# A change to a kernel

A Trainium2 kernel in raw Bass. Each change is traced through the code before it is run; then its result is given, and at the end why.

## The inputs

From the reference program:

~~~python
kernel_name = 'mk_decoder_preln_d1_seqx_r8_3b52e6'
~~~

The reference program's inputs, by name, type and shape:

~~~text
x: float32 [16, 64, 256]
ctx_512: float32 [16, 64, 64]
L0_attn_wq_codes: float32 [256, 2048]
L0_attn_wq_scales: float32 [8, 2048]
L0_attn_bq: float32 [2048]
L0_attn_wk_codes: float32 [256, 2048]
L0_attn_wk_scales: float32 [8, 2048]
L0_attn_bk: float32 [2048]
L0_attn_wv_codes: float32 [256, 2048]
L0_attn_wv_scales: float32 [8, 2048]
L0_attn_bv: float32 [2048]
L0_attn_wo_codes: float32 [2048, 256]
L0_attn_wo_scales: float32 [64, 256]
L0_attn_bo: float32 [256]
L0_xattn_Wq: float32 [2048, 256]
L0_xattn_w_kc_q: float32 [16, 128, 192]
L0_xattn_w_kc_kv: float32 [16, 128, 64]
L0_xattn_W_qr: float32 [16, 192, 64]
L0_xattn_W_kr: float32 [16, 64, 64]
L0_xattn_Wo: float32 [256, 2048]
L0_ffn_Wg: float32 [16, 256]
L0_ffn_W1: float32 [16, 176, 256]
L0_ffn_W3: float32 [16, 176, 256]
L0_ffn_W2: float32 [16, 256, 176]
L0_ffn_Ws1: float32 [352, 256]
L0_ffn_Ws3: float32 [352, 256]
L0_ffn_Ws2: float32 [256, 352]
~~~

## The kernel

This version passes the check below. Parts that the changes do not touch are left out, as marked.

~~~python
from contextlib import ExitStack
import concourse.bass as bass
from concourse import mybir
F = mybir.dt.float32
R = mybir.dt.float32r
ALU = mybir.AluOpType
ACT = mybir.ActivationFunctionType
AX = mybir.AxisListType.X
NT = 8
NH = 16
NU = 18
INV_SQRT_D = 128.0 ** -0.5
class Lane:
    def __init__(self, eng, sem):
        self.eng, self.sem, self.n, self.seen = eng, sem, 0, {}
    def after(self, *events):
        for e in events:
            if e is None:
                continue
            who, sem, v = e
            if self.seen.get(who, 0) < v:
                self.eng.wait_ge(sem, v)
                self.seen[who] = v
        return self.eng
    def mark(self, ins):
        self.n += 1
        ins.then_inc(self.sem, 1)
        return (self.sem.name, self.sem, self.n)
class Bank:
    def __init__(self, ap):
        self.ap, self.read = ap, ()
class Ring:
    def __init__(self, items):
        self.items, self.i = items, 0
    def take(self):
        x = self.items[self.i % len(self.items)]
        self.i += 1
        return x
def program(nc, x, codes, scl, woc, wos, bq, bk, bv, bo, tabs, cks, tri, kvc, wqr, wkr, kckv, wot, wqx,
            kcq, wg, w13, w2, out):
    with ExitStack() as ctx:
        def sem(name):
            return ctx.enter_context(nc.semaphore(name))
        pe = Lane(nc.tensor, sem("s_pe"))
        ac = Lane(nc.scalar, sem("s_act"))
        dv = Lane(nc.vector, sem("s_dve"))
        po = Lane(nc.gpsimd, sem("s_pool"))
        sp = Lane(nc.sync, sem("s_sp"))
        def at(name, offset, shape, dt=F):
            return nc.alloc_sbuf_tensor_at(name, shape, dt, offset=offset)
        dma_sems = {}
        def load(lane, key, dst, src, *free):
            if key not in dma_sems:
                dma_sems[key] = [sem("d_" + key), 0]
            s = dma_sems[key]
            lane.after(*free)
            lane.eng.dma_start(dst, src).then_inc(s[0], 16)
            s[1] += 16
            return ("d_" + key, s[0], s[1])
        ofs = [(nc.sbuf_base + 31) // 32 * 32]
        def keep(name, shape, dt=F):
            n = 4
            for d in shape[1:]:
                n *= d
            n = (n + 31) // 32 * 32
            t = at(name, ofs[0], shape, dt)
            ofs[0] += n
            return t
# ... lines 69 to 91 left out
        MF = ofs[0]
        raw = [at(f"raw{i}", MF + 12288 * i, [128, 2, 3, 512]) for i in range(2)]
        Mb = at("Mb", MF, [128, 32, 128])
        Fb = at("Fb", MF + 16384, [128, 8, 256])
        R1 = MF + 24576
        W = at("W", R1, [128, 2, 3, 2048], R)
        Ah = at("Ah", R1, [128, 2, 2, 1536], R)
        Al = at("Al", R1 + 24576, [128, 2, 2, 1536], R)
        w2r = [at(f"w2r{i}", R1 + 3072 * i, [128, 3, 256]) for i in range(2)]
        w2h = [at(f"w2h{i}", R1 + 6144 + 3072 * i, [128, 3, 256], R) for i in range(2)]
        w2l = [at(f"w2l{i}", R1 + 12288 + 3072 * i, [128, 3, 256], R) for i in range(2)]
        sl = [at(f"sl{i}", R1 + 18432 + 1408 * i, [128, 2, 176]) for i in range(2)]
        gg = [at(f"gg{i}", R1 + 21248 + 1536 * i, [128, 384]) for i in range(2)]
        gTh = [at(f"gTh{i}", R1 + 24320 + 1536 * i, [128, 384], R) for i in range(2)]
        gTl = [at(f"gTl{i}", R1 + 27392 + 1536 * i, [128, 384], R) for i in range(2)]
        GB = R1 + 30464
        lgT = at("lgT", GB, [128, 512])
        c1 = at("c1", GB + 5120, [128, 1024])
        c2 = at("c2", GB + 9216, [128, 1024])
        lg = at("lg", GB + 13312, [128, 64])
        sc = at("sc", GB + 13568, [128, 64])
        mk = at("mk", GB + 13824, [128, 64])
        mk2 = at("mk2", GB + 14080, [128, 64])
        gm = at("gm", GB + 14336, [128, 16])
        gr = at("gr", GB + 14400, [128, 16])
        g4 = at("g4", GB + 14464, [128, 4])
        gs = at("gs", GB + 14528, [128, 16])
        comb = at("comb", GB + 14592, [128, NT, 16])
        assert GB + 15104 <= R1 + 49152
        R2 = R1 + 49152
        wo = at("wo", R2, [128, NH, 256], R)
        S2 = R2 + 16384
        sclB = at("sclB", S2, [128, 2, 3, 512])
        wor = at("wor", S2 + 12288, [128, 4, 256])
        wob = at("wob", S2 + 16384, [128, 4, 256])
        Mq = at("Mq", S2, [128, 32, 128])
        Mk = at("Mk", S2 + 16384, [128, 8, 128])
        Fk = at("Fk", S2, [128, NH, 64])
        Fo = at("Fo", S2 + 4096, [128, NH, 256])
        Aq = [at(f"Aq{i}", S2 + 7168 * i, [128, 4, 256]) for i in range(2)]
        Akc = [at(f"Akc{i}", S2 + 7168 * i + 4096, [128, 4, 192]) for i in range(2)]
        wgr = at("wgr", R2 + 33280, [128, 2, 128])
        wgh = at("wgh", R2 + 34304, [128, 2, 128], R)
        wgl = at("wgl", R2 + 35328, [128, 2, 128], R)
# ... lines 136 to 142 left out
        V = at("V", R3 + 16384, [128, 4, 512])
        Pb = at("Pb", R3 + 24576, [128, 16, 128])
        PT = [at(f"PT{i}", R3 + 32768 + 2048 * i, [128, 512]) for i in range(2)]
# ... lines 146 to 150 left out
        PX = at("PX", R3 + 36864, [128, 2, 8, 64])
        CT = at("CT", R3 + 40960, [128, 8, 128])
        kvr = at("kvr", R3 + 32768, [128, 16, 64])
        kvt = at("kvt", R3 + 36864, [128, 16, 64])
        kvu = sm[:, :].rearrange("p (b d) -> p b d", d=64)
        assert R3 + 45056 <= nc.sbuf_usable_end
        psum = nc.alloc_psum_tensor("psum", [128, 4096], F)
        banks = [Bank(psum[:, 512 * i:512 * i + 512]) for i in range(8)]
        ring = Ring([banks[i] for i in (0, 1, 4, 5)])
        SB = Bank(psum[:, 1024:2048])
        def b3(t2, c):
            return t2.rearrange("p (a c) -> p a c", c=c)
        def f32(ap):
            return ap.bitcast(F)
# ... lines 165 to 174 left out
        def load_w(hq, raw_free, scl_free, wo_free):
            e_scl[hq] = []
            for a, b in (((0, 2), (2, 3)) if hq == 0 else ((0, 3),)):
                ev = load(sp, f"raw{hq % 2}_{a}", raw[hq % 2][:, :, a:b, :], codes[hq][:, :, a:b, :], raw_free)
                for k in range(4):
                    es = load(sp, f"scl_{a}", sclB[32 * k:32 * k + 32, :, a:b, :],
                              scl[hq, k][:, a:b, :].partition_broadcast(32), scl_free)
                e_scl[hq].append((a, b, ev, es))
                if a == 0 and hq == 0:
                    e_x.append(load(sp, "x1", xs[:, 4:8, :], x[:, 4:8, :]))
            load(sp, "wor", wor[:, :, :], woc[hq], wo_free)
# ... lines 186 to 199 left out
        def weights(hq):
            for a, b, ev, es in e_scl[hq]:
                dv.after(ev, es)
                e_w[hq] = dv.mark(dv.eng.tensor_tensor(
                    W[:, :, a:b, 512 * hq:512 * hq + 512], raw[hq % 2][:, :, a:b, :], sclB[:, :, a:b, :], ALU.mult))
                if a == 0:
                    e_wqk[hq] = e_w[hq]
            dv.after(e_wor[hq])
            e_wo[hq] = dv.mark(dv.eng.tensor_tensor(wo[:, 4 * hq:4 * hq + 4, :], wor[:, :, :], wob[:, :, :],
                                                    ALU.mult))
        xh_read = [None] * 4
        e_xT = [None] * NT
        e_xh = [None] * NT
        def norm(tiles, ready):
            ev = {}
            for t, r in zip(tiles, ready):
                dv.after(r)
                ev[t] = dv.mark(dv.eng.bn_stats(bst[:, t % 4, 0:6], xs[:, t, :]))
            for t in tiles:
                dv.after(ev[t])
                ev[t] = dv.mark(dv.eng.bn_aggr(bst[:, t % 4, 6:8], bst[:, t % 4, 0:6]))
            for t in tiles:
                dv.after(ev[t])
                ev[t] = dv.mark(dv.eng.tensor_scalar(bst[:, t % 4, 7:8], bst[:, t % 4, 7:8], 1e-5, None, ALU.add))
            for t in tiles:
                po.after(ev[t], e_half)
                ev[t] = po.mark(po.eng.tensor_tensor(rst[:, t % 4:t % 4 + 1], bst[:, t % 4, 7:8], half[:, :],
                                                     ALU.pow))
            for t in tiles:
                i = t % 4
                dv.after(ev[t], xh_read[i])
                e_xh[t] = dv.mark(dv.eng.tensor_scalar(xh[:, i, :], xs[:, t, :], bst[:, i, 6:7], rst[:, i:i + 1],
                                                       ALU.subtract, ALU.mult))
        def norm_turn(t, xT_free=None):
            i = t % 4
            b = ring.take()
            pe.after(e_xh[t], e_id, *b.read)
            pe.eng.transpose(b.ap[:, 0:128], xh[:, i, 0:128], ident[:, :])
            e = pe.mark(pe.eng.transpose(b.ap[:, 128:256], xh[:, i, 128:256], ident[:, :]))
            xh_read[i] = e
            src = b3(b.ap[:, 0:256], 128)
            hi = xTh[:, :, 128 * t:128 * t + 128]
            ac.after(e, xT_free)
            e_hi = ac.mark(ac.eng.activation(hi, src, ACT.Copy))
            dv.after(e_hi)
            e = dv.mark(dv.eng.tensor_tensor(xTl[:, :, 128 * t:128 * t + 128], src, f32(hi), ALU.subtract))
            b.read = (e,)
            e_xT[t] = e
# ... lines 248 to 253 left out
        def project_qk(c):
            g, hq = divmod(c, 4)
            pe.after(e_wqk[hq], *[e_xT[4 * g + i] for i in range(4)])
            for h in range(4):
                for m in range(2):
                    b = ring.take()
                    pe.after(*b.read)
                    n = 0
# ... lines 262 to 267 left out
                    i = 4 * hq + h
                    if m == 0 or h < 3:
                        dst, bias, es = (qT, bqs, e_q) if m == 0 else (kT, bks, e_k)
                        ac.after(e, e_cst, qk_read[0])
                        es[h] = ac.mark(ac.eng.activation(dst[:, h, :], b.ap, ACT.Identity, bias=bias[:, i:i + 1]))
                        b.read = (es[h],)
                    else:
                        dv.after(e, e_cst, qk_read[0])
                        e_k[h] = dv.mark(dv.eng.tensor_scalar(kT[:, h, :], b.ap, bks[:, i:i + 1], None, ALU.add))
                        b.read = (e_k[h],)
                yield
        def project_v(c, tiles=range(4)):
            g, hq = divmod(c, 4)
# ... lines 281 to 301 left out
        e_exp = [None, None]
        def softmax(e_s, scale):
            ev = []
            for n in range(2):
# ... lines 306 to 319 left out
        def inverse_sums(n):
            g = slice(8 * n, 8 * n + 8)
            dv.after(e_exp[n], sm_read[0])
            e = dv.mark(dv.eng.tensor_reduce(sums[:, g], b3(sm[:, 512 * n:512 * n + 512], 64), AX, ALU.add))
            dv.after(e)
            dv.after(dv.mark(dv.eng.reciprocal(rs[:, g], sums[:, g])))
        def run(*parts):
            parts = list(parts)
            while parts:
                parts = [p for p in parts if next(p, parts) is not parts]
# ... lines 330 to 355 left out
        OB = [banks[6], banks[7]]
        def attend(c, more=None):
            g, hq = divmod(c, 4)
            e_pt, e_ot = [None] * 4, [None] * 4
            def turn(i):
                b = ring.take()
                pe.after(e_pb[i // 2], e_id, *b.read)
                for h in range(4):
                    ins = pe.eng.transpose(b.ap[:, 128 * h:128 * h + 128], Pb[:, 4 * i + h, :], ident[:, :])
                e = pe.mark(ins)
                pb_read[0] = e
                ac.after(e, pt_read[i % 2])
                e_pt[i] = ac.mark(ac.eng.activation(PT[i % 2][:, :], b.ap, ACT.Copy))
                b.read = (e_pt[i],)
# ... lines 370 to 384 left out
            def outs(i):
                b = OB[i // 2]
                pe.after(e_ot[i], e_wo[hq], *b.read)
                dst = b.ap[:, 256 * (i % 2):256 * (i % 2) + 256]
                for h in range(4):
                    for n, part in enumerate((OTh, OTl)):
                        ins = pe.eng.matmul(dst, part[i % 2][:, 128 * h:128 * h + 128], wo[:, 4 * hq + h, :],
                                            start=(hq == 0 and h == 0 and n == 0 and i % 2 == 0),
                                            stop=(hq == 3 and h == 3 and n == 1), skip_group_check=True)
                e = pe.mark(ins)
                ot_read[i % 2] = e
                return e
# ... lines 397 to 405 left out
            return e
        def add_rows(g, e_o, bs, also=None):
            out_ = []
            for i in range(4):
                b = bs[i // 2]
                dv.after(e_o, also)
                e = dv.mark(dv.eng.tensor_tensor(xs[:, 4 * g + i, :], b.ap[:, 256 * (i % 2):256 * (i % 2) + 256],
                                                 xs[:, 4 * g + i, :], ALU.add))
                b.read = (e,)
                out_.append(e)
            return out_
        def context():
# ... lines 418 to 432 left out
            for q in range(4):
# ... lines 434 to 437 left out
                ac.after(pe.mark(ins))
                ev = ac.mark(ac.eng.activation(kv1[:, 4 * q:4 * q + 4, :], b3(b.ap, 128), ACT.Copy))
                b.read = (ev,)
            return ev
        def bias_row():
# ... lines 443 to 445 left out
            e = dv.mark(dv.eng.tensor_tensor(bvl[:, :], bvs[:, :], f32(bvh[:, :]), ALU.subtract))
            b = ring.take()
            pe.after(e, *e_wo, *b.read)
            for h in range(NH):
                for n, part in enumerate((bvh, bvl)):
                    ins = pe.eng.matmul(b.ap[:, 0:256], part[:, h:h + 1].to_broadcast([128, 128]), wo[:, h, :],
                                        start=(h == 0 and n == 0), stop=(h == NH - 1 and n == 1))
            dv.after(pe.mark(ins))
            e = dv.mark(dv.eng.tensor_tensor(rowb[:, :], b.ap[:, 0:256], rowb[:, :], ALU.add))
            b.read = (e,)
            po.after(e, *e_xh)
            return po.mark(po.eng.tensor_tensor(xs[:, :, :], xs[:, :, :],
                                                rowb[:, :].unsqueeze(1).to_broadcast([128, NT, 256]), ALU.add))
        def query_key_blocks(free):
            load(sp, "mw", Mq[:, :, :], wqr, free)
            e = load(sp, "mw", Mk[:, :, :], wkr)
            for q in range(8):
                b = ring.take()
                pe.after(e, *b.read)
                for i in range(4):
# ... lines 466 to 469 left out
                ac.after(ep, e_w[2], e_w[3])
                ev = ac.mark(ac.eng.activation(Mb[:, 4 * q:4 * q + 4, :], b3(b.ap, 128), ACT.Copy))
                b.read = (ev,)
            return ep, ev
        def out_blocks(free):
            load(sp, "fw", Fk[:, :, :], kckv, free)
            e = load(sp, "fw", Fo[:, :, :], wot)
            for q in range(4):
                b = ring.take()
                pe.after(e, *b.read)
                for i in range(4):
# ... lines 481 to 485 left out
                ac.after(ep, e_w[3])
                ev = ac.mark(ac.eng.activation(Fb[:, 2 * q:2 * q + 2, :], b3(b.ap, 256), ACT.Copy))
                b.read = (ev,)
            return ep, ev
        e_aw = [None, None]
        def query_weights(free, w_free):
            read = [free, free]
            for q in range(4):
                load(sp, f"aw{q % 2}", Aq[q % 2][:, :, :], wqx[q], read[q % 2])
                e = load(sp, f"aw{q % 2}", Akc[q % 2][:, :, :], kcq[q])
                for i in range(4):
                    h = 4 * q + i
                    b = ring.take()
                    pe.after(e, *b.read)
                    for kt in range(2):
# ... lines 501 to 503 left out
                    for kt in range(2):
                        src = b3(b.ap[:, 192 * kt:192 * kt + 192], 96)
                        ac.after(ep, w_free)
                        ea = ac.mark(ac.eng.activation(Ah[:, kt, :, 96 * h:96 * h + 96], src, ACT.Copy))
                        dv.after(ea)
                    for kt in range(2):
                        src = b3(b.ap[:, 192 * kt:192 * kt + 192], 96)
                        ed = dv.mark(dv.eng.tensor_tensor(Al[:, kt, :, 96 * h:96 * h + 96], src,
                                                          f32(Ah[:, kt, :, 96 * h:96 * h + 96]), ALU.subtract))
                    b.read = (ed,)
                read[q % 2] = ep
                e_aw[:] = ep, ed
                yield
        tt_read = [None] * 4
        rp_read = [None] * 3
        e_rp = [None] * 12
        qp_read = [None, None]
        e_qp = [None, None]
        def rotate(g, j, e_a):
            bl, bh = ring.take(), ring.take()
            for half_, b in ((0, bl), (1, bh)):
                pe.after(e_a, *b.read, *[e_xT[4 * g + i] for i in range(4)])
                n = 0
                for kt in range(2):
                    for w, xp in ((Ah, xTh), (Ah, xTl), (Al, xTh)):
                        ins = pe.eng.matmul(b.ap, w[:, kt, half_, 128 * j:128 * j + 128],
                                            xp[:, kt, 512 * g:512 * g + 512], start=(n == 0), stop=(n == 5))
                        n += 1
                if half_ == 0:
                    e_lo = pe.mark(ins)
                else:
                    e_hi = pe.mark(ins)
            o = rp[j % 3]
            e_t = [None] * 4
            for n, (b, k, e) in enumerate(((bl, 0, e_lo), (bh, 1, e_hi), (bh, 2, e_hi), (bl, 3, e_lo))):
                dv.after(e, e_cst, tt_read[n])
                e_t[n] = dv.mark(dv.eng.tensor_tensor(
                    b3(tt[n][:, :], 64), b3(b.ap, 64),
                    tab[:, j % 3, k, :].unsqueeze(1).to_broadcast([128, 8, 64]), ALU.mult))
            bh.read = (e_t[2],)
            bl.read = (e_t[3],)
# ... lines 545 to 547 left out
            po.after(e_t[3])
            e = po.mark(po.eng.tensor_tensor(o[:, 1, :], tt[2][:, :], tt[3][:, :], ALU.add))
            tt_read[2] = tt_read[3] = e
            e_rp[j] = e
        def latent(g, hp, e_m):
            q, pair = divmod(hp, 2)
            j0 = 3 * q + pair
            b = ring.take()
            pe.after(e_m, e_rp[j0], e_rp[j0 + 1], *b.read)
            n = 0
            for kk in range(2):
                for half_ in range(2):
                    ins = pe.eng.matmul(b.ap, Mb[:, 4 * hp + 2 * kk + half_, :], rp[(j0 + kk) % 3][:, half_, :],
                                        start=(n == 0), stop=(n == 3))
                    n += 1
# ... lines 563 to 565 left out
            ac.after(e, qp_read[g])
            e = ac.mark(ac.eng.activation(qP[g][:, hp, :], b.ap, ACT.Copy))
            b.read = (e,)
            e_qp[g] = e
        px_read = [None]
        e_cp = [None, None]
        ct_read = [None]
        def cross_scores(t, e_kv):
            g, i = divmod(t, 4)
            pe.after(e_qp[g], e_kv, *SB.read)
            for q in range(2):
                for hp in range(8):
                    ins = pe.eng.matmul(SB.ap[64 * q:64 * q + 64, 128 * hp:128 * hp + 128],
                                        qP[g][:, hp, 128 * i + 64 * q:128 * i + 64 * q + 64], kv1[:, 2 * t + q, :],
                                        start=True, stop=True)
            e_s = pe.mark(ins)
            yield from softmax(e_s, 1.0)
            for n in range(2):
                inverse_sums(n)
                m3 = b3(sm[:, 512 * n:512 * n + 512], 64)
                e_cp[n] = dv.mark(dv.eng.tensor_tensor(
                    m3, m3, rs[:, 8 * n:8 * n + 8].unsqueeze(2).to_broadcast([128, 8, 64]), ALU.mult))
        e_px, e_ct = [None, None], [None, None]
        def cross_turn(t):
            for n in range(2):
                b = ring.take()
                pe.after(e_cp[n], *b.read)
                for k in range(4):
                    ins = pe.eng.transpose(b.ap[:, 128 * k:128 * k + 128],
                                           sm[:, 512 * n + 128 * k:512 * n + 128 * k + 128], ident[:, :])
                e = pe.mark(ins)
                sm_read[0] = e
                src = b.ap.rearrange("p (h b s) -> p b h s", b=2, s=64)
                dst = PX[:, :, 4 * n:4 * n + 4, :]
                if n == 0:
                    ac.after(e, px_read[0])
                    e_px[0] = ac.mark(ac.eng.activation(dst, src, ACT.Copy))
                else:
                    dv.after(e, px_read[0])
                    e_px[1] = dv.mark(dv.eng.tensor_copy(dst, src))
                b.read = (e_px[n],)
        def cross_values(t):
            for q in range(2):
                b = ring.take()
                pe.after(*e_px, *b.read)
                e = pe.mark(pe.eng.matmul(b.ap, kv2[:, 2 * t + q, :], PX[:, q, :, :].rearrange("p h s -> p (h s)"),
                                          start=True, stop=True))
                px_read[0] = e
                dst, src = CT[:, :, 64 * q:64 * q + 64], b3(b.ap, 64)
                if q == 0:
                    ac.after(e, ct_read[0])
                    e_ct[q] = ac.mark(ac.eng.activation(dst, src, ACT.Copy))
                else:
                    dv.after(e, ct_read[0])
                    e_ct[q] = dv.mark(dv.eng.tensor_copy(dst, src))
                b.read = (e_ct[q],)
        def cross_out(t, e_f):
            b = ring.take()
            pe.after(*e_ct, e_f, *b.read)
            for hp in range(8):
                ins = pe.eng.matmul(b.ap[:, 0:256], CT[:, hp, :], Fb[:, hp, :], start=(hp == 0), stop=(hp == 7))
            e = pe.mark(ins)
            ct_read[0] = e
            dv.after(e)
            e = dv.mark(dv.eng.tensor_tensor(xs[:, t, :], b.ap[:, 0:256], xs[:, t, :], ALU.add))
            b.read = (e,)
            norm((t,), (e,))
        NP = NU // 2
        G0, G1, NG = (0, 1, 2, 3), (4, 5, 6, 7), 4
        SEGS = [(p, G0) for p in range(NG)] + [(p, G1) for p in reversed(range(NG))]
        SEGS += [(p, G0 + G1) for p in range(NG, NP)]
        SLOT = [q % 2 if q < NG else (q - 1) % 2 for q in range(2 * NG)]
        SLOT += [(2 * NG - 1 + q) % 2 for q in range(NP - NG)]
        NS = len(SEGS)
        e_13r, e_2r, e_13, e_2 = [None] * NS, [None] * NS, [None] * NS, [None] * NS
        read13, read2 = [None] * NS, [None] * NS
        def load13(p, *free):
            e_13r[p] = load(sp, f"w13_{SLOT[p]}", w13r[SLOT[p]][:, :, :], w13[SEGS[p][0]], *free)
        def load2(p, *free):
            e_2r[p] = load(sp, f"w2_{SLOT[p]}", w2r[SLOT[p]][:, :, :], w2[SEGS[p][0]], *free)
        def split(p, read, e_r, raws, his, los, e_out, sub):
            s = SLOT[p]
            older = [read[q] for q in range(p) if SLOT[q] == s][-1:]
            ac.after(e_r[p], e_first, *older)
            e = ac.mark(ac.eng.activation(his[s][:, :, :], raws[s][:, :, :], ACT.Copy))
            sub.after(e)
            e_out[p] = sub.mark(sub.eng.tensor_tensor(los[s][:, :, :], raws[s][:, :, :], f32(his[s][:, :, :]),
                                                      ALU.subtract))
        def split13(p, sub=po):
            split(p, read13, e_13r, w13r, w13h, w13l, e_13, sub)
        def split2(p, sub=po):
            split(p, read2, e_2r, w2r, w2h, w2l, e_2, sub)
        e_comb = [None, None]
        gate_done = [None]
        def route(g, e_g):
            b = ring.take()
            pe.after(e_g, *b.read, *[e_xT[4 * g + i] for i in range(4)])
            n = 0
            for kt in range(2):
                for w, xp in ((wgh, xTh), (wgh, xTl), (wgl, xTh)):
                    ins = pe.eng.matmul(b.ap, w[:, kt, :], xp[:, kt, 512 * g:512 * g + 512], start=(n == 0),
                                        stop=(n == 5))
                    n += 1
            ac.after(pe.mark(ins), gate_done[0])
            e = ac.mark(ac.eng.activation(lgT[:, :], b.ap, ACT.Copy))
            b.read = (e,)
            b = ring.take()
            pe.after(e, *b.read)
            for i in range(4):
                ins = pe.eng.transpose(b.ap[:, 128 * i:128 * i + 128], lgT[:, 128 * i:128 * i + 128], ident[:, :])
            ev = pe.mark(ins)
            gate_done[0] = ev
            last = [ev]
            def step(ins):
                last[0] = dv.mark(ins)
                dv.after(last[0])
            dv.after(ev)
            src = b3(b.ap, 128)[:, :, 0:16]
            l3, s3, m3 = b3(lg[:, :], 16), b3(sc[:, :], 16), b3(mk2[:, :], 16)
            step(dv.eng.tensor_reduce(g4[:, :], src, AX, ALU.max))
            step(dv.eng.tensor_tensor(l3, src, g4[:, :].unsqueeze(2).to_broadcast([128, 4, 16]), ALU.subtract))
            b.read = (last[0],)
            ac.after(last[0])
            e = ac.mark(ac.eng.activation(lg[:, :], lg[:, :], ACT.Exp))
            dv.after(e)
            step(dv.eng.tensor_reduce(g4[:, :], l3, AX, ALU.add))
            step(dv.eng.reciprocal(g4[:, :], g4[:, :]))
            step(dv.eng.tensor_tensor(s3, l3, g4[:, :].unsqueeze(2).to_broadcast([128, 4, 16]), ALU.mult))
            step(dv.eng.tensor_reduce(gm[:, :], b3(sc[:, :], 4), AX, ALU.max))
            mine = b3(gm[:, :], 4).unsqueeze(3).to_broadcast([128, 4, 4, 4])
            other = b3(gm[:, :], 4).unsqueeze(2).to_broadcast([128, 4, 4, 4])
            a4 = c1[:, 0:64].rearrange("p (t a b) -> p t a b", a=4, b=4)
            b4 = c2[:, 0:64].rearrange("p (t a b) -> p t a b", a=4, b=4)
            step(dv.eng.tensor_tensor(a4, other, mine, ALU.is_gt))
            step(dv.eng.tensor_tensor(b4, other, mine, ALU.is_equal))
            tr = tris[:, 0:4, 0:4].unsqueeze(1).to_broadcast([128, 4, 4, 4])
            step(dv.eng.tensor_tensor(b4, b4, tr, ALU.mult))
            step(dv.eng.tensor_tensor(c1[:, 0:64], c1[:, 0:64], c2[:, 0:64], ALU.add))
            step(dv.eng.tensor_reduce(gr[:, :], b3(c1[:, 0:64], 4), AX, ALU.add))
            step(dv.eng.tensor_scalar(gr[:, :], gr[:, :], 2.0, None, ALU.is_lt))
            step(dv.eng.tensor_scalar(gs[:, :], gr[:, :], -1.0, None, ALU.add))
            step(dv.eng.tensor_tensor(b3(mk2[:, :], 4), b3(sc[:, :], 4),
                                      gr[:, :].unsqueeze(2).to_broadcast([128, 16, 4]), ALU.mult))
            step(dv.eng.tensor_tensor(b3(mk2[:, :], 4), b3(mk2[:, :], 4),
                                      gs[:, :].unsqueeze(2).to_broadcast([128, 16, 4]), ALU.add))
            mine = m3.unsqueeze(3).to_broadcast([128, 4, 16, 16])
            other = m3.unsqueeze(2).to_broadcast([128, 4, 16, 16])
            step(dv.eng.tensor_tensor(c1[:, :].rearrange("p (t a b) -> p t a b", a=16, b=16), other, mine,
                                      ALU.is_gt))
            step(dv.eng.tensor_tensor(c2[:, :].rearrange("p (t a b) -> p t a b", a=16, b=16), other, mine,
                                      ALU.is_equal))
            tr = tris[:, :, :].rearrange("p a b -> p (a b)").unsqueeze(1).to_broadcast([128, 4, 256])
            step(dv.eng.tensor_tensor(b3(c2[:, :], 256), b3(c2[:, :], 256), tr, ALU.mult))
            step(dv.eng.tensor_tensor(c1[:, :], c1[:, :], c2[:, :], ALU.add))
            step(dv.eng.tensor_reduce(mk[:, :], b3(c1[:, :], 16), AX, ALU.add))
            step(dv.eng.scalar_tensor_tensor(
                out=comb[:, 4 * g:4 * g + 4, :].rearrange("p t e -> p (t e)"), in0=mk[:, :], scalar=4.0,
                in1=sc[:, :], op0=ALU.is_lt, op1=ALU.mult))
            e_comb[g] = last[0]
        hB = Ring([banks[0], banks[1]])
        tB = Ring([banks[2], banks[3]])
        yB = [banks[i] for i in (4, 5, 6, 7)]
        sl_read, gg_read, gt_read = [None, None], [None, None], [None, None]
        e_gg, e_gt = {}, {}
        def hidden(n):
            q, t = seq[n]
            p, s = SEGS[q][0], SLOT[q]
            for u in range(2):
                b = hB.take()
                pe.after(e_13[q], e_xT[t], *b.read)
                k = 0
                for kt in range(2):
                    for xp, w in ((xTh, w13h), (xTh, w13l), (xTl, w13h)):
                        ins = pe.eng.matmul(b.ap[:, 0:352], xp[:, kt, 128 * t:128 * t + 128],
                                            w[s][:, kt, 352 * u:352 * u + 352], start=(k == 0), stop=(k == 5))
                        k += 1
                e = pe.mark(ins)
                if t == SEGS[q][1][-1] and u == 1:
                    read13[q] = e
                ac.after(e, sl_read[n % 2])
                e = ac.mark(ac.eng.activation(sl[n % 2][:, u, :], b.ap[:, 0:176], ACT.Silu))
                dv.after(e, gg_read[n % 2])
                dst = gg[n % 2][:, 176 * u:176 * u + 176]
                if p == 0:
                    e = dv.mark(dv.eng.tensor_tensor(dst, sl[n % 2][:, u, :], b.ap[:, 176:352], ALU.mult))
                else:
                    x_ = 2 * (p - 1) + u
                    dv.after(e_comb[t // 4])
                    e = dv.mark(dv.eng.scalar_tensor_tensor(
                        out=dst, in0=sl[n % 2][:, u, :], scalar=comb[:, t, x_:x_ + 1], in1=b.ap[:, 176:352],
                        op0=ALU.mult, op1=ALU.mult))
                b.read = (e,)
            sl_read[n % 2] = e
            e_gg[n] = e
        def turn_hidden(n):
            b = tB.take()
            pe.after(e_gg[n], e_ggz, *b.read)
            for c in range(3):
                ins = pe.eng.transpose(b.ap[:, 128 * c:128 * c + 128], gg[n % 2][:, 128 * c:128 * c + 128],
                                       ident[:, :])
            e = pe.mark(ins)
            gg_read[n % 2] = e
            ac.after(e, gt_read[n % 2])
            e = ac.mark(ac.eng.activation(gTh[n % 2][:, :], b.ap[:, 0:384], ACT.Copy))
            dv.after(e)
            e = dv.mark(dv.eng.tensor_tensor(gTl[n % 2][:, :], b.ap[:, 0:384], f32(gTh[n % 2][:, :]), ALU.subtract))
            b.read = (e,)
            e_gt[n] = e
        y_open = set()
        last_of = {t: max(q for q in range(NS) if t in SEGS[q][1]) for t in range(NT)}
        def down(n):
            q, t = seq[n]
            s = SLOT[q]
            b = yB[t // 2]
            pe.after(e_gt[n], e_2[q], *b.read)
            first = t // 2 not in y_open
            y_open.add(t // 2)
            dst = b.ap[:, 256 * (t % 2):256 * (t % 2) + 256]
            k = 0
            for c in range(3):
                for gp, w in ((gTh, w2h), (gTh, w2l), (gTl, w2h)):
                    ins = pe.eng.matmul(dst, gp[n % 2][:, 128 * c:128 * c + 128], w[s][:, c, :],
                                        start=(first and k == 0), stop=(q == last_of[t] and k == 8),
                                        skip_group_check=True)
                    k += 1
            e = pe.mark(ins)
            gt_read[n % 2] = e
            if t == SEGS[q][1][-1]:
                read2[q] = e
            if q == last_of[t]:
                e_y[t] = e
# ... lines 797 to 800 left out
        load_w(1, None, e_w[0], e_wo[0])
        run(project_qk(0))
        e_kv = context()
        norm(range(4, 8), (e_x[1],) * 4)
        project_v(0)
        for t in range(4, 8):
            norm_turn(t)
        for c in range(8):
            if c in (0, 1, 2):
                weights(c + 1)
                if c < 2:
                    load_w(c + 2, e_w[c], e_w[c + 1], e_wo[c + 1])
            run(scores(c), project_qk(c + 1) if c < 7 else query_weights(e_fp, e_proj[7]))
            e_o = attend(c, (lambda i: project_v(c + 1, (i,))) if c < 7 else None)
            if c == 3:
                e_rb = bias_row()
# ... lines 817 to 820 left out
            if c == 4:
                for t in range(4):
                    norm_turn(t, e_proj[3])
                e_fp, e_f = out_blocks(e_mp)
                e_wg = load(sp, "gate", wgr[:, :, :], wg, e_fp)
        e_ap, e_a = e_aw
        e_x2 = add_rows(1, e_o, OB)
        norm(range(4, 8), e_x2)
        ring.items = [banks[i] for i in (0, 1, 4, 5, 6, 7)]
        tt_read = list(v_read)
        qp_read = [qk_read[0], e_ap]
        rp_read = [ot_read[1]] * 3
        px_read[0] = ct_read[0] = ot_read[1]
        load13(0, e_ap, ot_read[1])
        def steps_of(g):
            done = 0
            for j in range(12):
                yield lambda j=j: rotate(g, j, e_a)
                while done < 8 and 3 * (done // 2) + done % 2 + 1 < j:
                    yield lambda hp=done: latent(g, hp, e_m)
                    done += 1
            while done < 8:
                yield lambda hp=done: latent(g, hp, e_m)
                done += 1
        for k, step in enumerate(steps_of(0)):
            step()
            if k in (2, 4, 6, 8):
                norm_turn(4 + k // 2 - 1, e_proj[7])
        def cross(g, fill, after_last, plan):
            def more(n):
                for _ in range(n):
                    step = next(fill, None)
                    if step:
                        step()
            last = None
            for t in range(4 * g, 4 * g + 4):
                part = cross_scores(t, e_kv)
                for n in plan[0]:
                    next(part, None)
                    more(n)
                for _ in part:
                    pass
                more(plan[1])
                cross_turn(t)
                if last is not None:
                    norm_turn(last, after_last())
                more(plan[2])
                cross_values(t)
                more(plan[3])
                cross_out(t, e_f)
                more(plan[4])
                last = t
            while step := next(fill, None):
                step()
            norm_turn(last, after_last())
        e_first = ot_read[1]
        dv.after(e_wg)
        e = dv.mark(dv.eng.tensor_copy(wgh[:, :, :], wgr[:, :, :]))
        dv.after(e)
        e_g = dv.mark(dv.eng.tensor_tensor(wgl[:, :, :], wgr[:, :, :], f32(wgh[:, :, :]), ALU.subtract))
        split13(0)
        cross(0, steps_of(1), lambda: e_qp[0], ((1, 1, 0), 1, 0, 1, 1))
        load2(0, e_qp[1])
        load13(1, e_qp[1])
        load2(1)
        load13(2, e_13[0])
        dv.after(e_qp[1])
        for i in range(2):
            e_ggz = dv.mark(dv.eng.memset(gg[i][:, 352:384], 0.0))
        e_first = e_qp[1]
        split2(0, dv)
        split13(1)
        split2(1)
        e_y = [None] * NT
        seq = [(q, t) for q in range(NS) for t in SEGS[q][1]]
        def prepare(n):
            q, t = seq[n]
            i = SEGS[q][1].index(t)
            if q + 1 == NG or q + 1 >= NS:
                return
            if i == 0 and q >= 1:
                prev = [r for r in range(q) if SLOT[r] == SLOT[q + 1] and e_2[r]][-1]
                if q + 1 != 2:
                    load13(q + 1, e_13[prev])
                load2(q + 1, e_2[prev])
            if i == 1 and q >= 1:
                split13(q + 1)
            if i == 2 and q >= 1:
                split2(q + 1)
        def expert_steps(a, b):
            for n in range(a, b):
                def one(n=n):
                    hidden(n)
                    prepare(n)
                def two(n=n):
                    if n >= 1:
                        turn_hidden(n - 1)
                    if n >= 2:
                        down(n - 2)
                yield one
                yield two
        hB = Ring([banks[0], banks[1]])
        tB = Ring([banks[6], banks[7]])
        ring.items = [banks[6], banks[7]]
        dv.after(e_tri)
        route(0, e_g)
        cross(1, expert_steps(0, 4 * NG), lambda: e_qp[1], ((2, 2, 1), 1, 0, 1, 1))
        route(1, e_g)
        tB = Ring([Bank(SB.ap[:, 0:512]), Bank(SB.ap[:, 512:1024])])
        for b in tB.items:
            b.read = SB.read
        for step in expert_steps(4 * NG, len(seq)):
            step()
        turn_hidden(len(seq) - 1)
        down(len(seq) - 2)
        down(len(seq) - 1)
        for t in range(NT):
            dv.after(e_y[t | 1])
            e = dv.mark(dv.eng.tensor_tensor(xs[:, t, :], yB[t // 2].ap[:, 256 * (t % 2):256 * (t % 2) + 256],
                                             xs[:, t, :], ALU.add))
            if t % 2:
                e_out = load(sp, "out", out[:, t - 1:t + 1, :], xs[:, t - 1:t + 1, :], e)
        sp.after(e_out)
def constants():
    import numpy as np
    f = np.float32
    def table(length, dim):
        inv = (f(1.0) / np.power(f(10000.0), np.arange(0, dim, 2, dtype=f) / f(dim))).astype(f)
        a = np.arange(length, dtype=f)[:, None] * inv[None, :]
        return np.repeat(np.sin(a).astype(f), 2, axis=-1), np.repeat(np.cos(a).astype(f), 2, axis=-1)
# ... lines 951 to 1018 left out
def kernel(**inputs):
# ... lines 1020 to 1022 left out
    from concourse.bass_utils import run_bass_kernel_spmd as _run
    arrays = layout({k: _np.asarray(v) for k, v in inputs.items()})
    nc = _bacc.Bacc("TRN2", target_bir_lowering=False, num_devices=1)
    ins, aps = {}, {}
    for name, a in arrays.items():
        ins[f"in_{name}"] = a
        aps[name] = nc.dram_tensor(f"in_{name}", a.shape, _mybir.dt.from_np(a.dtype), kind="ExternalInput").ap()
    out = nc.dram_tensor("out_0", (128, 8, 256), _mybir.dt.float32, kind="ExternalOutput").ap()
# ... lines 1031 to 1035 left out
~~~

## The check

Each version is built for the chip and then run in the instruction-level simulator with its race detector on. The run must end, and the outputs must be finite and agree with the reference within bounds. A version can fail by a data race, a semaphore race, a deadlock, NaN or inf, wrong values, a read of memory that it has not written, or a refusal by the build. The simulator fills memory that was never written with NaN and refuses most reads of bytes that still belong to an earlier tile. The race detector takes semaphore waits and drains, with what follows from them, as order. Queue order serves between TensorE's matmuls and transposes, except in the row-tile case below; on another engine it does not order a compute instruction's write after an earlier compute instruction's read, whatever the distance. It also counts as data races, when nothing orders them, two engines on one PSUM bank and 32-partition quadrant, reads included; two matmuls from different row tiles of one tiling mode into one bank and quadrant; and two Pool instructions in which different Q7 cores both read or both write the same 16 partitions, the cores being counted from each operand's start partition. A wait on an engine's compute instruction covers its earlier compute instructions. Most reads of SBUF or PSUM bytes last written under another tensor's name are refused, padding included.

## Change 1, to the kernel above

~~~diff
--- before.py
+++ after.py
@@ -117,7 +117,8 @@
         g4 = at("g4", GB + 14464, [128, 4])
         gs = at("gs", GB + 14528, [128, 16])
         comb = at("comb", GB + 14592, [128, NT, 16])
-        assert GB + 15104 <= R1 + 49152
+        combh = at("combh", GB + 15104, [128, 4, 16])
+        assert GB + 15104 + 256 <= R1 + 49152
         R2 = R1 + 49152
         wo = at("wo", R2, [128, NH, 256], R)
         S2 = R2 + 16384
@@ -597,12 +598,8 @@
                 sm_read[0] = e
                 src = b.ap.rearrange("p (h b s) -> p b h s", b=2, s=64)
                 dst = PX[:, :, 4 * n:4 * n + 4, :]
-                if n == 0:
-                    ac.after(e, px_read[0])
-                    e_px[0] = ac.mark(ac.eng.activation(dst, src, ACT.Copy))
-                else:
-                    dv.after(e, px_read[0])
-                    e_px[1] = dv.mark(dv.eng.tensor_copy(dst, src))
+                ac.after(e, px_read[0])
+                e_px[n] = ac.mark(ac.eng.activation(dst, src, ACT.Copy))
                 b.read = (e_px[n],)
         def cross_values(t):
             for q in range(2):
@@ -612,12 +609,8 @@
                                           start=True, stop=True))
                 px_read[0] = e
                 dst, src = CT[:, :, 64 * q:64 * q + 64], b3(b.ap, 64)
-                if q == 0:
-                    ac.after(e, ct_read[0])
-                    e_ct[q] = ac.mark(ac.eng.activation(dst, src, ACT.Copy))
-                else:
-                    dv.after(e, ct_read[0])
-                    e_ct[q] = dv.mark(dv.eng.tensor_copy(dst, src))
+                ac.after(e, ct_read[0])
+                e_ct[q] = ac.mark(ac.eng.activation(dst, src, ACT.Copy))
                 b.read = (e_ct[q],)
         def cross_out(t, e_f):
             b = ring.take()
@@ -632,10 +625,9 @@
             norm((t,), (e,))
         NP = NU // 2
         G0, G1, NG = (0, 1, 2, 3), (4, 5, 6, 7), 4
-        SEGS = [(p, G0) for p in range(NG)] + [(p, G1) for p in reversed(range(NG))]
+        SEGS = [(p, G) for G in (G0, G1) for p in range(NG)]
         SEGS += [(p, G0 + G1) for p in range(NG, NP)]
-        SLOT = [q % 2 if q < NG else (q - 1) % 2 for q in range(2 * NG)]
-        SLOT += [(2 * NG - 1 + q) % 2 for q in range(NP - NG)]
+        SLOT = [q % 2 for q in range(len(SEGS))]
         NS = len(SEGS)
         e_13r, e_2r, e_13, e_2 = [None] * NS, [None] * NS, [None] * NS, [None] * NS
         read13, read2 = [None] * NS, [None] * NS
@@ -669,6 +661,7 @@
             ac.after(pe.mark(ins), gate_done[0])
             e = ac.mark(ac.eng.activation(lgT[:, :], b.ap, ACT.Copy))
             b.read = (e,)
+            yield
             b = ring.take()
             pe.after(e, *b.read)
             for i in range(4):
@@ -691,6 +684,7 @@
             step(dv.eng.tensor_reduce(g4[:, :], l3, AX, ALU.add))
             step(dv.eng.reciprocal(g4[:, :], g4[:, :]))
             step(dv.eng.tensor_tensor(s3, l3, g4[:, :].unsqueeze(2).to_broadcast([128, 4, 16]), ALU.mult))
+            yield
             step(dv.eng.tensor_reduce(gm[:, :], b3(sc[:, :], 4), AX, ALU.max))
             mine = b3(gm[:, :], 4).unsqueeze(3).to_broadcast([128, 4, 4, 4])
             other = b3(gm[:, :], 4).unsqueeze(2).to_broadcast([128, 4, 4, 4])
@@ -708,12 +702,14 @@
                                       gr[:, :].unsqueeze(2).to_broadcast([128, 16, 4]), ALU.mult))
             step(dv.eng.tensor_tensor(b3(mk2[:, :], 4), b3(mk2[:, :], 4),
                                       gs[:, :].unsqueeze(2).to_broadcast([128, 16, 4]), ALU.add))
+            yield
             mine = m3.unsqueeze(3).to_broadcast([128, 4, 16, 16])
             other = m3.unsqueeze(2).to_broadcast([128, 4, 16, 16])
             step(dv.eng.tensor_tensor(c1[:, :].rearrange("p (t a b) -> p t a b", a=16, b=16), other, mine,
                                       ALU.is_gt))
             step(dv.eng.tensor_tensor(c2[:, :].rearrange("p (t a b) -> p t a b", a=16, b=16), other, mine,
                                       ALU.is_equal))
+            yield
             tr = tris[:, :, :].rearrange("p a b -> p (a b)").unsqueeze(1).to_broadcast([128, 4, 256])
             step(dv.eng.tensor_tensor(b3(c2[:, :], 256), b3(c2[:, :], 256), tr, ALU.mult))
             step(dv.eng.tensor_tensor(c1[:, :], c1[:, :], c2[:, :], ALU.add))
@@ -721,6 +717,8 @@
             step(dv.eng.scalar_tensor_tensor(
                 out=comb[:, 4 * g:4 * g + 4, :].rearrange("p t e -> p (t e)"), in0=mk[:, :], scalar=4.0,
                 in1=sc[:, :], op0=ALU.is_lt, op1=ALU.mult))
+            if g == 0:
+                step(dv.eng.tensor_scalar(combh[:, :, :], comb[:, 0:4, :], 0.5, None, ALU.mult))
             e_comb[g] = last[0]
         hB = Ring([banks[0], banks[1]])
         tB = Ring([banks[2], banks[3]])
@@ -742,17 +740,28 @@
                 e = pe.mark(ins)
                 if t == SEGS[q][1][-1] and u == 1:
                     read13[q] = e
+                half_ = q < NG
+                part = sl[n % 2][:, u, :]
                 ac.after(e, sl_read[n % 2])
-                e = ac.mark(ac.eng.activation(sl[n % 2][:, u, :], b.ap[:, 0:176], ACT.Silu))
+                if half_:
+                    e = ac.mark(ac.eng.activation(part, b.ap[:, 0:176], ACT.Tanh, scale=0.5))
+                    dv.after(e)
+                    e = dv.mark(dv.eng.scalar_tensor_tensor(out=part, in0=part, scalar=1.0, in1=b.ap[:, 0:176],
+                                                            op0=ALU.add, op1=ALU.mult))
+                else:
+                    e = ac.mark(ac.eng.activation(part, b.ap[:, 0:176], ACT.Silu))
                 dv.after(e, gg_read[n % 2])
                 dst = gg[n % 2][:, 176 * u:176 * u + 176]
-                if p == 0:
-                    e = dv.mark(dv.eng.tensor_tensor(dst, sl[n % 2][:, u, :], b.ap[:, 176:352], ALU.mult))
+                if p == 0 and half_:
+                    e = dv.mark(dv.eng.scalar_tensor_tensor(out=dst, in0=part, scalar=0.5, in1=b.ap[:, 176:352],
+                                                            op0=ALU.mult, op1=ALU.mult))
+                elif p == 0:
+                    e = dv.mark(dv.eng.tensor_tensor(dst, part, b.ap[:, 176:352], ALU.mult))
                 else:
                     x_ = 2 * (p - 1) + u
                     dv.after(e_comb[t // 4])
                     e = dv.mark(dv.eng.scalar_tensor_tensor(
-                        out=dst, in0=sl[n % 2][:, u, :], scalar=comb[:, t, x_:x_ + 1], in1=b.ap[:, 176:352],
+                        out=dst, in0=part, scalar=(combh if half_ else comb)[:, t, x_:x_ + 1], in1=b.ap[:, 176:352],
                         op0=ALU.mult, op1=ALU.mult))
                 b.read = (e,)
             sl_read[n % 2] = e
@@ -854,21 +863,16 @@
                         step()
             last = None
             for t in range(4 * g, 4 * g + 4):
-                part = cross_scores(t, e_kv)
-                for n in plan[0]:
-                    next(part, None)
-                    more(n)
-                for _ in part:
-                    pass
-                more(plan[1])
+                run(cross_scores(t, e_kv))
+                more(plan[0])
                 cross_turn(t)
                 if last is not None:
                     norm_turn(last, after_last())
+                more(plan[1])
+                cross_values(t)
                 more(plan[2])
-                cross_values(t)
+                cross_out(t, e_f)
                 more(plan[3])
-                cross_out(t, e_f)
-                more(plan[4])
                 last = t
             while step := next(fill, None):
                 step()
@@ -879,7 +883,7 @@
         dv.after(e)
         e_g = dv.mark(dv.eng.tensor_tensor(wgl[:, :, :], wgr[:, :, :], f32(wgh[:, :, :]), ALU.subtract))
         split13(0)
-        cross(0, steps_of(1), lambda: e_qp[0], ((1, 1, 0), 1, 0, 1, 1))
+        cross(0, steps_of(1), lambda: e_qp[0], (3, 0, 1, 1))
         load2(0, e_qp[1])
         load13(1, e_qp[1])
         load2(1)
@@ -888,15 +892,12 @@
         for i in range(2):
             e_ggz = dv.mark(dv.eng.memset(gg[i][:, 352:384], 0.0))
         e_first = e_qp[1]
-        split2(0, dv)
-        split13(1)
-        split2(1)
         e_y = [None] * NT
         seq = [(q, t) for q in range(NS) for t in SEGS[q][1]]
         def prepare(n):
             q, t = seq[n]
             i = SEGS[q][1].index(t)
-            if q + 1 == NG or q + 1 >= NS:
+            if q + 1 >= NS:
                 return
             if i == 0 and q >= 1:
                 prev = [r for r in range(q) if SLOT[r] == SLOT[q + 1] and e_2[r]][-1]
@@ -907,7 +908,7 @@
                 split13(q + 1)
             if i == 2 and q >= 1:
                 split2(q + 1)
-        def expert_steps(a, b):
+        def expert_steps(a, b, also):
             for n in range(a, b):
                 def one(n=n):
                     hidden(n)
@@ -919,17 +920,36 @@
                         down(n - 2)
                 yield one
                 yield two
+                if n in also:
+                    yield also[n]
         hB = Ring([banks[0], banks[1]])
         tB = Ring([banks[6], banks[7]])
         ring.items = [banks[6], banks[7]]
         dv.after(e_tri)
-        route(0, e_g)
-        cross(1, expert_steps(0, 4 * NG), lambda: e_qp[1], ((2, 2, 1), 1, 0, 1, 1))
-        route(1, e_g)
+        r0, r1 = route(0, e_g), route(1, e_g)
+        def early(n):
+            if n == 0:
+                split2(0)
+                split13(1)
+                next(r0)
+                next(r0)
+            elif n == 1:
+                split2(1)
+                next(r0)
+            else:
+                next(r0, None)
+                if n == 3:
+                    next(r0, None)
+        cross(1, expert_steps(0, 4 * NG, {n: (lambda n=n: early(n)) for n in range(4)}), lambda: e_qp[1],
+              (5, 2, 1, 1))
         tB = Ring([Bank(SB.ap[:, 0:512]), Bank(SB.ap[:, 512:1024])])
         for b in tB.items:
             b.read = SB.read
-        for step in expert_steps(4 * NG, len(seq)):
+        ring.items = tB.items
+        def later(n):
+            for _ in range(2 if n == 0 else 1):
+                next(r1, None)
+        for step in expert_steps(4 * NG, len(seq), {4 * NG + n: (lambda n=n: later(n)) for n in range(4)}):
             step()
         turn_hidden(len(seq) - 1)
         down(len(seq) - 2)
~~~

### Trace

1. The hunks in order.
 - `combh` is added at GB+15104, [128,4,16] fp32, 256 bytes.
 - `cross_turn`: both halves of `PX` go through ACT.
 - `cross_values`: both halves of `CT` go through ACT.
 - `SEGS` runs p=0..3 ascending for G1 too; `SLOT` is q % 2.
 - `route` becomes a generator with four yields, and for g=0 writes `combh`.
 - `hidden`: for q < NG, Tanh with scale 0.5 plus an in-place DVE op on `sl`.
 - `cross`: scores run whole; the plan has four entries.
 - Eager `split2(0, dv)`, `split13(1)`, `split2(1)` go; `prepare` loses its q+1 == NG skip; `expert_steps` takes `also`.
 - `early` and `later` drive r0 and r1; `ring.items` becomes the `SB` halves after `cross(1)`.

2. `combh` space. GB = R1+30464, so it covers R1+45568 to R1+45824, inside 49152. `comb` is 8·16·4 = 512 bytes and ends exactly at GB+15104. Earlier owners are `W` and `Al`. DVE runs `dv.after(e_qp[1])` before any route work; `e_qp[1]` follows the last latent matmul on PE, which is issued after every `rotate(1)` read of `Al`. The bytes are free.

3. Is `combh` written before it is read, under that name? The step after `comb` writes all 64 columns, and `step` makes DVE wait on each result. `e_comb[0] = last[0]` is taken after it, and `hidden` runs `dv.after(e_comb[t // 4])`. Index t stays in 0..3 because q < 4 means G0. Closed, provided `e_comb[0]` is set in time (step 6).

4. `PX` and `CT` on ACT. The activation carries the old wait `ac.after(e, px_read[0])`, and `pe.after(*e_px)` now waits two ACT events. The first `PX` write waits `ot_read[1]`. `CT` is alike, with `ct_read[0]`. Two DVE waits vanish: does any DVE write lean on them? DVE rewrites `sums` and `sm` behind `dv.after(e_exp[n], sm_read[0])`; `sm_read` comes from transposes that waited `e_cp`, so the earlier read of `rs` is covered too. `xs` adds keep `dv.after(e)`. Each bank now has one reader, and `b.read` names it.

5. Slots by hand. NS = 4+4+5 = 13. `split(p)` takes older = read[p-2].
 - q=0: nothing in `prepare`.
 - n=4 (q=1, i=0): prev = 0; `load2(2, e_2[0])`. `load13(2, e_13[0])` was issued beforehand.
 - n=5: `split13(2)`, older `read13[0]`, set by hidden(3).
 - n=6: `split2(2)`, older `read2[0]`, set by down(3), which ran in step two of n=5.
 - n=12 (q=3): `load13(4, e_13[2])` fetches w13[0] into slot 0; n=13 splits it before hidden(16).
 - q=11 prepares 12 from prev = 10; q=12 returns.
 Each reload waits the subtraction that last read the raw slot; that wait in turn implies the previous load's count arrived, so one DMA semaphore does not mix two loads.

6. Does every event exist when its user is traced? `after` silently skips None, so a late definition would drop a wait. `early(0)`, after step two of n=0, does `split2(0)`, `split13(1)` and two nexts. down(0) comes at step two of n=2 and hidden(4) later still. `early(1)` supplies `e_2[1]`, needed by down(4). `route` has four yields, so five nexts finish it: 2, 1, 1, then the first next of n=3. `e_comb[0]` therefore exists before hidden(4), the first with p = 1. `later` gives 2+1+1+1 = 5 by n=19; hidden(20) is q=5, p=1, the first use of `e_comb[1]`. Tiles 16..19 have p = 0.

7. The `split2` targets overlay `Ah`. ACT waits `e_first`, which is `e_qp[1]` by then, and Pool waits that ACT event. Moving `split2(0)` from DVE to Pool keeps all operands in SBUF and start partitions at 0, so the Q7 cores keep their own partitions. hidden(0) now precedes the splits: its ACT write of `sl` waits its own matmuls, issued on PE after the rotates.

8. Can a yield leave a PSUM bank unguarded? The first bank has `b.read = (e,)` before the first yield. The second is taken, transposed, read by max and subtract, and gets `b.read` with no yield between. `tB` and `ring` hold the same Bank objects (6 and 7), so interleaved takes see each other's readers. During `cross(1)` only t=0..3 reach `down`, in banks 4 and 5, while `hB` holds 0 and 1 and `SB` 2 and 3.

9. After `cross(1)`, r1 takes the `SB` halves, again the same objects as `tB`, seeded with `SB.read`. down(16) opens bank 6 with start; it waits that Bank's last reader. `route(1)` no longer touches banks 6 and 7, so y partial sums there are not overwritten. The Trainium skill's PSUM page says a first matmul clears bits for the whole bank in its quadrants; only the first `down` per pair sets start, so this stays sound. `SB.read` is set in the left-out softmax lines, which the diff does not change.

10. Scratch across yields: `c1`, `c2`, `sc`, `mk2` lie above GB, while `sl`, `gg`, `gTh` and `gTl` end below it. r1 starts after r0 has ended, and its ACT write of `lgT` waits `gate_done[0]`. DVE waits after each `step`, so nothing is pending at a yield.

11. `hidden` arithmetic and order. ACT writes tanh(x/2); DVE waits it and forms (tanh+1)·x in place; `dv.after(e, gg_read[n % 2])` then waits that DVE event before `part` is read. This matters because the skill's VectorE page warns that the DRAIN after every DVE op does not make a same-engine read-after-write safe. The result times 0.5, or times `combh`, is Silu times the weight. Each DVE op has one PSUM tensor input. `b.read` is the last DVE read, behind the ACT read. The next ACT write of `sl` waits `sl_read`.

12. `cross` counts: four-entry plans match plan[0..3]. `cross(0)` takes 5 steps a tile for 20; `cross(1)` takes 9 for 32+4 = 36, and leftovers are drained. Every wait names an event issued earlier in the trace, so no cycle of waits forms.

13. No fault follows from the printed lines. The riskiest new access is the in-place DVE update of `sl` followed at once by its read, closed by `dv.after(e, gg_read[n % 2])`; next is `combh`, closed by `e_comb[0]` after the fifth next. The forecast is a pass, with some doubt left for omitted buffer placements.

Verdict before the run: it passes the check (chance of passing: 88 in 100).

### Result

The version passed the check.

## Why change 1 passed

A near version read memory that it had not written, or went out of bounds:

~~~text
RuntimeError: Attempt to read data for sbuf tensor comb_104 (id: 61) accessed memory that's potentially conflicting with
  - Al_78 (line 50, 
~~~

From that version to this one:

~~~diff
--- before.py
+++ after.py
@@ -947,5 +947,8 @@
             b.read = SB.read
         ring.items = tB.items
-        for step in expert_steps(4 * NG, len(seq), {4 * NG + n: (lambda: next(r1, None)) for n in range(5)}):
+        def later(n):
+            for _ in range(2 if n == 0 else 1):
+                next(r1, None)
+        for step in expert_steps(4 * NG, len(seq), {4 * NG + n: (lambda n=n: later(n)) for n in range(4)}):
             step()
         turn_hidden(len(seq) - 1)
~~~

Most exposed is the read of `comb` for tiles 4..7. `route` is now a generator with four `yield`s, so only its fifth `next` runs `e_comb[g] = last[0]`. `hidden(20)` is q=5, p=1, t=4, the first to use `e_comb[1]`. `later` advances r1 by 2, 1, 1, 1 at n=16..19, five in all, so the write of `comb` and its event precede that read.

The near version gave one `next` at each of n=16..20. `expert_steps` yields `one` and `two` before `also[n]`, so its fifth `next` came after `hidden(20)`. `e_comb[1]` was still None, `Lane.after` skips None, and the `comb` read was issued ahead of its write on DVE. The upper half of `comb` then held bytes last written under `Al`, whose range R1+24576 to R1+49152 covers it. The message names exactly `comb_104` and `Al_78`. It does not name the instruction; `hidden(20)` is the likely reader.

The rule comes from the check, as the message shows it: most reads of bytes last written under another tensor's name are refused. That None drops a wait silently comes from the code. The first group gets its fifth `next` in `early(3)`, before `hidden(4)`.

On a chip. No chip run of this version is shown, and a pass in the simulator leaves that open.

The trace in hindsight. Step 6 decided it: it counted five `next`s by n=19 against `hidden(20)`, exactly the count the near version missed. Step 10 overstates "so nothing is pending at a yield": at the first `yield` the ACT copy into `lgT` has not been waited for; `pe.after(e, *b.read)` does that on resuming. Step 6's "Tiles 16..19" misnames the steps n=16..19, which are tiles 4..7 at q=4; that they have p = 0 is right. The counts recomputed in steps 2, 5, 6 and 12 hold: 45568 to 45824 bytes, prev 0, 2 and 10, 20 and 36 steps. Step 7 rests partly on left-out declarations of the `w13` buffers, step 9 on the left-out softmax lines for `SB.read`. The pass settles, for the simulator, the doubt about omitted placements.

To carry over. When straight-line tracing code becomes a generator advanced at intervals, count the `next` calls up to its last statement and compare with the first consumer in trace order, above all where a missing event is skipped silently.
